# A change to a kernel

A Trainium2 kernel in raw Bass. Each change is traced through the code before it is run; then its result is given, and at the end why.

## The inputs

The reference program's inputs, by name, type and shape:

~~~text
L0_attn_x: float32 [4, 1024, 128]
L0_attn_ln_gamma: float32 [128]
L0_attn_ln_beta: float32 [128]
L0_attn_w_qkv: float32 [128, 384]
L0_attn_b_qkv: float32 [384]
L0_attn_w_out: float32 [128, 128]
L0_attn_b_out: float32 [128]
L0_ffn_Wg_s: float32 [256, 128]
L0_ffn_Wu_s: float32 [256, 128]
L0_ffn_Wd_s: float32 [128, 256]
L0_ffn_Wg: float32 [8, 256, 128]
L0_ffn_Wu: float32 [8, 256, 128]
L0_ffn_Wd: float32 [8, 128, 256]
L0_ffn_Wr: float32 [8, 128]
L0_ffn_rb: float32 [8]
L1_attn_Wq: float32 [2048, 128]
L1_attn_Wk: float32 [2048, 128]
L1_attn_Wv: float32 [2048, 128]
L1_attn_Wo: float32 [128, 2048]
L1_attn_lambda_q1: float32 [8, 128]
L1_attn_lambda_k1: float32 [8, 128]
L1_attn_lambda_q2: float32 [8, 128]
L1_attn_lambda_k2: float32 [8, 128]
L1_attn_rms_scale: float32 [256]
L1_ffn_w_gate: float32 [352, 128]
L1_ffn_w_up: float32 [352, 128]
L1_ffn_w_down: float32 [128, 352]
~~~

## The kernel

This version passes the check below. Parts that the changes do not touch are left out, as marked.

~~~python
import math
from contextlib import ExitStack
import numpy as np
import concourse.bass as bass
from concourse import mybir
F32 = mybir.dt.float32
F32R = mybir.dt.float32r
BF16 = mybir.dt.bfloat16
ALU = mybir.AluOpType
ACT = mybir.ActivationFunctionType
X = mybir.AxisListType.X
P = 128
EPS = 1e-5
BANK = 512
ds = bass.ds
def stepper(engine, semaphore, base=0):
# ... lines 17 to 24 left out
    engine.nop(nofuse=True)
def sbuf(nc, ctx, name, shape, dt=F32):
    return ctx.enter_context(nc.sbuf_tensor(name, shape, dt))
class Core:
    def __init__(self, nc, ctx, dram):
        self.nc, self.ctx, self.dram = nc, ctx, dram
        self.B, self.T, self.C = dram["x"].shape
        self.tiles = self.B * self.T // P
# ... lines 33 to 40 left out
        self.ps = ctx.enter_context(nc.psum_tensor("ps", [P, 8, BANK], F32))
# ... lines 42 to 44 left out
def semaphore(core, name):
    return core.ctx.enter_context(core.nc.semaphore(name))
class Norm:
    def __init__(self, core, ctx, name, n, groups=1):
        self.core, self.n = core, n
# ... lines 50 to 56 left out
def norm_moments(norm, dve, rows, use, group=0):
# ... lines 58 to 64 left out
def norm_rstd(norm, pool, use, group=0):
# ... lines 66 to 69 left out
    pool.tensor_tensor(norm.rstd[:, columns], norm.rstd[:, columns], norm.core.minus_half[:, 0:norm.n],
                       ALU.pow).then_inc(norm.inverse, 1)
# ... lines 72 to 80 left out
HEAD = 8
GROUP = 4
PARTS = 3
SCORE_PRODUCTS = ((0, 0), (1, 0), (2, 0), (0, 1), (1, 1), (0, 2))
STACK_HALF = 64
class Stacks:
    RING = 3
    LOADS = 2 * (PARTS + len(SCORE_PRODUCTS))
    def __init__(self, core, ctx, q_parts_dram, k_parts_dram, router):
        sb = lambda name, shape, dt=F32: sbuf(core.nc, ctx, name, shape, dt)
        self.k = sb("k_stacks", [P, self.RING, 2, core.T], BF16)
        self.q = sb("q_stacks", [P, self.RING, 2, core.T], BF16)
        self.v1 = sb("v_and_one", [P, self.RING, core.per_batch, GROUP, 32])
        pairs = GROUP * core.per_batch
        self.mx_half, self.mx = sb("maxima_of_halves", [P, 2, 2, 2, pairs // 2, 1]), sb("maxima", [P, pairs])
        self.neg_rest, self.neg_parts = sb("neg_max_rest", [pairs, P]), sb("neg_max_parts", [pairs, PARTS, P], BF16)
# ... lines 97 to 102 left out
        self.stored, self.third_part = semaphore(core, "qk_parts_stored"), semaphore(core, "qk_third_part")
        self.loaded = [semaphore(core, f"stack_loaded{r}") for r in range(self.RING)]
    def store(self, queue, b):
        heads = slice(b * GROUP * 4, (b + 1) * GROUP * 4)
        for which, dst in ((0, self.q_parts), (1, self.k_parts)):
            queue.wait_ge(self.third_part, 2 * b + which + 1)
            for part in range(PARTS):
                out = dst[part, heads] if which == 0 else dst[heads, part]
                queue.dma_start(out, self.parts[:, which, b, part, :]).then_inc(self.stored, 16)
    def load(self, queue, u, r, side):
        heads = ds(u * GROUP + 2 * side, 2)
        base = STACK_HALF * side
        row = base
        for n in range(PARTS, 0, -1):
            queue.dma_start(self.k[row:row + n * HEAD, r, :, :], self.kd[0:n * HEAD, heads]).then_inc(self.loaded[r], 16)
            row += n * HEAD
        for n, (_, part) in enumerate(SCORE_PRODUCTS):
            row = base + n * HEAD
            queue.dma_start(self.q[row:row + HEAD, r, :, :], self.qd[part, :, heads]).then_inc(self.loaded[r], 16)
def qkv_phase(core, v_units, o_units, stacks, padded_weights):
    nc, d, ps, PB, B = core.nc, core.dram, core.ps, core.per_batch, core.B
    C, T = core.C, core.T
    ONES = float(np.array([0x3F803F80], np.uint32).view(np.float32)[0])
    HT, QK, V = 0, 2, 6
    with ExitStack() as ctx:
        sb = lambda name, shape, dt=F32: sbuf(core.nc, ctx, name, shape, dt)
# ... lines 129 to 131 left out
        bv, bo = sb("b_v_rows", [P, C]), stacks.bo
        x_norm, u_norm = Norm(core, ctx, "x_norm", PB, B), Norm(core, ctx, "u_norm", PB, B)
        shift = sb("u_norm_shift", [P, B, PB])
        u, hn = stacks.u, v_units.rearrange("p u t c -> p (u t c)").rearrange("p (b t c) -> p b t c", b=B, c=C)
        hT = sb("hT", [P, 2, T])
        full = o_units.rearrange("p t u c -> p (t u c)").rearrange("p (w r t) -> p w r t", w=2, r=2)
        parts = stacks.parts = sb("qk_parts", [P, 2, B, PARTS, T], BF16)
        x_in = [semaphore(core, f"x_in{b}") for b in range(B)]
# ... lines 140 to 147 left out
        rest_made, third_part = semaphore(core, "qk_rest_made"), stacks.third_part
# ... lines 149 to 155 left out
        with nc.Block() as block:
            @block.sync
            def _(sp):
                rows = d["x"].rearrange("b (t p) c -> p b t c", p=P)
                for b in range(B):
# ... lines 161 to 163 left out
                stacks.store(sp, 0)
                sp.wait_ge(stacks.stored, 16 * 2 * PARTS)
                sp.wait_ge(stack_ones, 2 * stacks.RING)
                for side in range(2):
                    stacks.load(sp, 0, 0, side)
            @block.vector
            def _(dve):
# ... lines 171 to 191 left out
                def take_v(b):
                    dve.wait_ge(v_psum, b + 1)
                    v_rows = v_units[:, b * GROUP:(b + 1) * GROUP, :, :].rearrange("p g t c -> p t g c")
                    nc.vector.tensor_tensor(v_rows, ps[:, V:V + 2, :].rearrange("p k (t g c) -> p (k t) g c", g=GROUP, c=32),
                                            bv[:].rearrange("p (o g c) -> p o g c", o=1, g=GROUP).to_broadcast([P, PB, GROUP, 32]),
# ... lines 197 to 211 left out
                for b in range(B):
# ... lines 213 to 217 left out
            def _(pool):
# ... lines 219 to 224 left out
                pool.memset(stacks.v1[:], 0.0).then_inc(v1_zeroed, 1)
# ... lines 226 to 235 left out
                for b in range(B):
                    u_rstd(b)
                    if b + 2 < B:
                        norm_rstd(x_norm, pool, b + 2, b + 2)
                    if b == 0:
                        pool.wait_ge(v1_zeroed, 1)
                        pool.memset(stacks.v1[:, :, :, :, HEAD:HEAD + 1], 1.0).then_inc(v1_ones, 1)
                        pool.wait_ge(v1_ones, 1)
                        for r in range(stacks.RING):
                            for side in range(2):
                                row = STACK_HALF * side + 32
                                pool.memset(stacks.k[row:row + 32, r].bitcast(F32), ONES).then_inc(stack_ones, 1)
                                pool.wait_ge(stack_ones, 2 * r + side + 1)
            @block.scalar
            def _(act):
# ... lines 251 to 282 left out
                for b in range(B):
                    take_full(b)
                    if b + 1 < B:
                        take_hT(b + 1)
                    if b + 2 < B:
# ... lines 288 to 290 left out
            def _(pe):
# ... lines 292 to 302 left out
                for b in range(B):
                    pe.wait_ge(hT_ready, b + 1)
                    for which in range(2):
                        if b:
                            pe.wait_ge(qk_full, 2 * (b - 1) + which + 1)
                        for half in range(T // BANK):
                            ins = nc.tensor.matmul(ps[:, QK + 2 * which + half, :], w[:, which * C:(which + 1) * C],
                                                   hT[:, b % 2, half * BANK:(half + 1) * BANK], start=True, stop=True)
                        ins.then_inc(qk_psum, 1)
                    if b + 1 < B:
# ... lines 313 to 319 left out
def attention_phase(core, v_units, o_units, stacks, fp4_weights, router, expert_weights, later):
    nc, ps, PB, T = core.nc, core.ps, core.per_batch, core.T
    UNITS = core.B * 4
    RING = stacks.RING
    HALF = STACK_HALF
    NAT_ROWS = HEAD * len(SCORE_PRODUCTS)
    ROWS = NAT_ROWS + PARTS
    SCALE = 1.0 / math.sqrt(HEAD)
    HALVES = T // BANK
    QT = BANK // P
    PAIRS = GROUP * PB
    STEPS = HALVES * PB
    PT = 4
    S_RING, NAT, NAT_BUFS, PV = 3, 3, 2, 7
    ORDER = (0, 2, 1, 3)
    LAG = 2
    LOADS = stacks.LOADS
    EARLY = 7
    SPLIT = STEPS - 4
    cut = [EARLY + (PAIRS - EARLY) * k // SPLIT for k in range(SPLIT + 1)]
    jobs_at = [range(cut[k], cut[k + 1]) for k in range(SPLIT)] + [range(0, 1), range(1, 3), range(3, 5), range(5, EARLY)]
    def sequence(u):
        order = []
        for k in range(STEPS):
            if u + (1 if k < SPLIT else 2) < UNITS:
                order += [("max", j) for j in jobs_at[k]]
            if k == SPLIT and u + 1 < UNITS:
                order.append(("shift", 0))
            if k == LAG and u:
                order.append(("o", 1))
            if k == PB + LAG:
                order.append(("o", 0))
        return order
    first = [("max", j) for j in range(PAIRS)] + [("early", 0), ("shift", 0)] + [("early", j) for j in range(1, EARLY)]
    taken = {(-1, job): n for n, job in enumerate(first)}
    for u in range(UNITS):
# ... lines 356 to 361 stand in the diff
        sb = lambda name, shape, dt=F32: sbuf(core.nc, ctx, name, shape, dt)
        kst, qst, v1, loaded = stacks.k, stacks.q, stacks.v1, stacks.loaded
# ... lines 364 to 369 stand in the diff
        u_added = semaphore(core, "x_plus_u")
        shift_in = [semaphore(core, f"shift_loaded{r}") for r in range(RING)]
        nat_psum, nat_max = semaphore(core, "scores_by_query"), semaphore(core, "nat_free")
        mx_ready, shift = semaphore(core, "maxima_ready"), semaphore(core, "shift_steps")
# ... lines 374 to 380 stand in the diff
        last_turn = taken[UNITS - 2, ("shift", 0)]
        def units(engine, unit):
            for u in range(UNITS):
                unit(u, u // RING, u % RING, u % 2)
        def ahead(turn, r, n):
            return turn + (r + n) // RING, (r + n) % RING
        def exists(u):
            return u < UNITS
        def starts(u):
            return u == 0
        def rows_of(h):
            return HALF * (h // 2), h % 2
        def send_shift(sp, u, r):
            sp.wait_ge(shift, (u + 1) * PARTS)
            for part in range(PARTS):
                for side in range(2):
                    row = HALF * side + NAT_ROWS + part
                    sp.dma_start(qst[row:row + 1, r, :, :].rearrange("p h (t q) -> p (h t) q", q=P),
                                 neg_parts[side * PAIRS // 2:(side + 1) * PAIRS // 2, part, :]).then_inc(shift_in[r], 16)
        with nc.Block() as block:
            @block.sync
            def _(sp):
                for b in range(1, core.B):
                    stacks.store(sp, b)
                    if b < RING:
                        for side in range(2):
                            stacks.load(sp, b, b, side)
                sp.wait_ge(stacks.stored, 16 * 2 * PARTS * core.B)
                send_shift(sp, 0, 0)
                send_shift(sp, 1, 1)
                prefetch(sp, later)
                def unit(u, turn, r, odd):
                    if exists(u + 2) and not starts(u):
                        sp.wait_ge(s_psum, u * STEPS * GROUP)
                        for side in range(2):
                            stacks.load(sp, u + 2, (r + 2) % RING, side)
                    if exists(u + 1):
                        send_shift(sp, u + 1, (r + 1) % RING)
                for u in range(1, UNITS):
                    unit(u, u // RING, u % RING, u % 2)
            @block.gpsimd
            def _(pool):
                def copy_v(u):
                    if u >= RING:
                        pool.wait_ge(pv, (u - RING + 1) * STEPS + PV0)
                    pool.tensor_copy(v1[:, u % RING, :, :, 0:HEAD], v_units[:, u, :, :].rearrange(
# ... lines 427 to 436 stand in the diff
                pool.tensor_tensor(core.x[:], core.x[:], stacks.bo[:].rearrange("p (o c) -> p o c", o=1).to_broadcast(
                    [P, core.tiles, core.C]), ALU.add).then_inc(u_added, 1)
# ... lines 439 to 445 stand in the diff
                    if c < router.POOL_ROWS:
# ... lines 447 to 453 stand in the diff
                    taken_by(turn)
                    p, t, half = j // (2 * PB), j // 2 % PB, j % 2
                    bank = NAT + 2 * buf
# ... lines 457 to 463 stand in the diff
                    taken_by(turn)
                    if sent is not None:
                        dve.wait_ge(*sent)
                    m = ps[0:PAIRS, NAT + 2 * buf, 0:P]
                    nc.vector.tensor_scalar(neg_parts[:, 0, :], m, -1.0, None, ALU.mult).then_inc(shift, 1)
                    dve.wait_ge(shift, u * PARTS + 1)
# ... lines 470 to 480 stand in the diff
                def unit(u, turn, r, odd):
                    for k in range(STEPS):
                        if k == SPLIT and exists(u + 1):
                            join_halves(odd ^ 1, turn_of(u, odd, ("max", PAIRS - 1))[0])
                        if exists(u + (1 if k < SPLIT else 2)):
                            for j in jobs_at[k]:
# ... lines 487 to 495 stand in the diff
                            if c == 0:
                                dve.wait_ge(u_added, 2)
                            router.wait_oT(dve, c)
                            nc.vector.tensor_copy(router.oT[:, c % 2, :], ps[:, CHUNK_OT, :]).then_inc(router.oT_ready, 1)
                            router.add(dve, c, CHUNK_OUT)
                            if c == router.FRONT - 1:
                                dve.wait_ge(fp4_weights.arrived, 16 * len(fp4_weights.loads))
                                fp4_round(dve, fp4_rounder, stepper(dve, fp4_rounded), fp4_weights.w[:], fp4_weights.w[:])
                for j in range(PAIRS):
                    maximum(0, j, *turn_of(-1, 0, ("max", j)))
                join_halves(0, turn_of(-1, 0, ("max", PAIRS - 1))[0])
                maximum(1, 0, *turn_of(-1, 0, ("early", 0)))
                split_maxima(0, None, *turn_of(-1, 0, ("shift", 0)))
                for j in range(1, EARLY):
                    maximum(1, j, *turn_of(-1, 0, ("early", j)))
                units(dve, unit)
                divide_o(UNITS - 1, 1, *turn_of(UNITS, 0, ("o", 1)))
            @block.scalar
            def _(act):
                act.sem_inc(s_free, S0)
                def take_o(u, half, before):
                    act.wait_ge(pv, u * STEPS + (half + 1) * PB + PV0)
# ... lines 518 to 523 stand in the diff
                            before = (u - 1, odd ^ 1, ("o", 0))
                            take_o(u - 1, 1, turn_of(*before)[0])
                        if k == PB + LAG:
                            take_o(u, 0, None if starts(u) else turn_of(u, odd, ("o", 1))[0])
                        act.wait_ge(pv, u * STEPS + k + 1)
                        for i, h in enumerate(ORDER):
# ... lines 530 to 542 stand in the diff
                    for side in range(2):
                        rows = slice(HALF * side, HALF * side + NAT_ROWS)
                        ins = nc.tensor.matmul(ps[:, NAT + 2 * buf + side, :], qst[rows, r, p, t * P:(t + 1) * P],
                                               kst[rows, r, p, half * BANK:(half + 1) * BANK], start=True, stop=True)
                    ins.then_inc(nat_psum, 1)
                def transpose_maxima(u, turn, buf):
                    free_turn(turn)
                    pe.wait_ge(mx_ready, u + 1)
                    nc.tensor.transpose(ps[0:PAIRS, NAT + 2 * buf, 0:P], mx[:], core.ident[:]).then_inc(nat_psum, 1)
                def products_with_v(u, r, k, first=True, second=True):
                    half, kb = divmod(k, PB)
                    if first:
                        pe.wait_ge(s_free, u * STEPS * GROUP + (k + 1) * GROUP + S0)
                        if k == 0:
                            pe.wait_ge(v_ready, u + 1)
                        if kb == 0 and not (starts(u) and half == 0):
                            pe.wait_ge(oT_out, 2 * u + half)
                    queries = slice(0 if first else BANK // 2, BANK if second else BANK // 2)
                    for h in range(GROUP):
                        ins = nc.tensor.matmul(ps[32 * h:32 * h + 32, PV, queries], v1[:, r, kb, h, :], probs[:, k % PT, h, queries],
# ... lines 563 to 565 left out
                def transpose_o(u, half, turn, buf):
                    free_turn(turn)
                    pe.wait_ge(oT_out, 2 * u + half + 1)
                    for t in range(QT):
                        ins = nc.tensor.transpose(ps[:, NAT + 2 * buf, t * P:(t + 1) * P], oT[:, t * P:(t + 1) * P], core.ident[:])
                    ins.then_inc(nat_psum, 1)
                def unit(u, turn, r, odd):
                    pe.wait_ge(shift_in[r], 16 * 2 * PARTS * (turn + 1))
                    for k in range(STEPS):
                        half, kb = divmod(k, PB)
                        n = 1 if k < SPLIT else 2
                        jobs = list(jobs_at[k]) if exists(u + n) else []
                        if k == SPLIT and exists(u + 2):
                            next_turn, next_r = ahead(turn, r, 2)
                            pe.wait_ge(loaded[next_r], 16 * LOADS * (next_turn + 1))
                        late = k % PB == LAG
                        for i, h in enumerate(ORDER):
                            pe.wait_ge(s_free, u * STEPS * GROUP + k * GROUP + i + 1)
                            base, p = rows_of(h)
                            rows = slice(base, base + ROWS)
                            nc.tensor.matmul(ps[:, (r + k + i) % S_RING, :], kst[rows, r, p, kb * P:(kb + 1) * P],
                                             qst[rows, r, p, half * BANK:(half + 1) * BANK],
                                             start=True, stop=True).then_inc(s_psum, 1)
                            if i != 1:
                                for j in jobs[i // 2:i // 2 + 1] if i < 3 else jobs[2:]:
                                    scores_by_query((r + n) % RING, j, *turn_of(u, odd, ("max", j)))
                            part = (True, True) if late and i == 3 else (i == 1, i == 3)
                            if any(part) and not (late and i == 1):
                                if k >= LAG:
                                    products_with_v(u, r, k - LAG, *part)
                                elif not starts(u):
                                    products_with_v(u - 1, (r - 1) % RING, STEPS + k - LAG, *part)
                        if k == SPLIT and exists(u + 1):
                            transpose_maxima(u + 1, *turn_of(u, odd, ("shift", 0)))
                        if k == LAG and not starts(u):
                            transpose_o(u - 1, 1, *turn_of(u, odd, ("o", 1)))
                        if k == PB + LAG:
# ... lines 603 to 609 stand in the diff
                            router.project_o(pe, chunk_out[k], expert_weights.w_out, CHUNK_OUT, chunk_out[k] > 0)
                pe.wait_ge(loaded[0], 16 * LOADS)
                for j in range(PAIRS):
                    scores_by_query(0, j, *turn_of(-1, 0, ("max", j)))
                pe.wait_ge(loaded[1], 16 * LOADS)
                scores_by_query(1, 0, *turn_of(-1, 0, ("early", 0)))
                transpose_maxima(0, *turn_of(-1, 0, ("shift", 0)))
                for j in range(1, EARLY):
                    scores_by_query(1, j, *turn_of(-1, 0, ("early", j)))
                units(pe, unit)
                for k in range(STEPS - LAG, STEPS):
                    products_with_v(UNITS - 1, (UNITS - 1) % RING, k)
                transpose_o(UNITS - 1, 1, *turn_of(UNITS, 0, ("o", 1)))
class Router:
    TC = BANK // P
    SLOTS = 6
    FRONT = 6
    POOL_ROWS = 4
# ... lines 628 to 630 left out
        self.core, self.C = core, core.C
# ... lines 632 to 640 left out
        self.norm = Norm(self.core, ctx, "router", self.TC, self.CHUNKS)
# ... lines 642 to 649 left out
    def transpose_o(self, pe, c, o_units, bank, reused):
        b, half = divmod(c, 2)
        if reused:
            pe.wait_ge(self.oT_ready, c)
        for t in range(self.TC):
            ins = pe.transpose(self.core.ps[:, bank, self.tile(t)],
                               o_units[:, half * self.TC + t, b * GROUP:(b + 1) * GROUP, :].rearrange("p g c -> p (g c)"), self.core.ident[:])
# ... lines 657 to 664 left out
    def transpose_z(self, pe, c):
        if c < self.POOL_ROWS:
            pe.wait_ge(self.z_pool, c + 1)
        elif c in self.ACT_ROWS:
# ... lines 669 to 703 left out
    def take_zT(self, act, c, zb, zH):
# ... lines 705 to 707 left out
        act.copy(zb[:, c % 2, :], self.core.ps[:, self.z_bank(c), :]).then_inc(self.zb_ready, 1)
        act.copy(zH[:, c * BANK:(c + 1) * BANK], self.core.ps[:, self.z_bank(c), :]).then_inc(self.zH_done, 1)
# ... lines 710 to 725 left out
    def take_logits(self, dve, c, logits, rb):
        E = logits.shape[2]
        dve.wait_ge(self.lg_psum, c + 1)
        dve.tensor_tensor(logits[:, self.tiles(c), :], self.core.ps[:, self.LOGITS + c % 2, 0:self.TC * E].rearrange("p (t e) -> p t e", e=E),
                          rb[:].rearrange("p (o e) -> p o e", o=1).to_broadcast([P, self.TC, E]), ALU.add).then_inc(self.lg_done, 1)
    def deviation(self, pool, c):
        norm, shift = self.norm, self.shift[:, c, :]
# ... lines 733 to 744 left out
def router_phase(core, router, o_units, w, zH, zL, logits, wrT, rb, route, diff_weights):
    OT, OUT = 0, 2
    with ExitStack() as ctx:
        zb = sbuf(core.nc, ctx, "z_chunk_T", [P, 2, BANK])
        last = range(router.FRONT, router.CHUNKS)
        with core.nc.Block() as block:
            @block.tensor
            def _(pe):
                for c in last:
                    router.transpose_o(pe, c, o_units, OT + c % 2, False)
# ... lines 755 to 766 left out
            def _(act):
                for c in last:
                    router.wait_oT(act, c)
                    act.copy(router.oT[:, c % 2, :], core.ps[:, OT + c % 2, :]).then_inc(router.oT_ready, 1)
# ... lines 771 to 782 left out
            def _(dve):
                router.vector_rows(dve, 5)
                diff_weights.dots(dve)
                for n, c in enumerate(last):
# ... lines 787 to 808 left out
def transpose_jobs(core, name, arrived, loads, jobs):
    nc, ps = core.nc, core.ps
    BANKS = 8
    made = semaphore(core, name + "_transposed")
    out = [semaphore(core, name + "_copied_scalar"), semaphore(core, name + "_copied_vector")]
    steps, scalar, vector, last = [0, 0], [], [], []
    for n, (sources, dst, low) in enumerate(jobs):
# ... lines 816 to 821 left out
        elif n % 2 == 0:
# ... lines 823 to 832 left out
    with nc.Block() as block:
        @block.tensor
        def _(pe):
            if loads:
                pe.wait_ge(arrived, 16 * loads)
            for n, (sources, _dst, _low) in enumerate(jobs):
# ... lines 839 to 842 left out
                for i, src in enumerate(sources):
# ... lines 844 to 846 left out
        def _(act):
            for n in scalar:
                act.wait_ge(made, n + 1)
                nc.scalar.copy(jobs[n][1], bank(n)).then_inc(out[0], 1)
# ... lines 851 to 860 left out
class DifferentialRows:
    def __init__(self, core, ctx):
        self.core = core
        self.TC = BANK // P
        self.CHUNKS = core.tiles // self.TC
        sb = lambda name, shape, dt=F32: sbuf(core.nc, ctx, name, shape, dt)
        self.norm = Norm(core, ctx, "diff", self.TC, self.CHUNKS)
# ... lines 868 to 882 left out
        norm, tiles, shift = self.norm, self.tiles(c), self.shift[:, c, :]
# ... lines 884 to 905 left out
    def high(self, act, c):
        act.wait_ge(self.zT_psum, c + 1)
        self.core.nc.scalar.copy(self.zH[:, self.columns(c)], self.zT).then_inc(self.high_done, 1)
# ... lines 909 to 912 left out
class Route:
    GROUPS = 4
    def __init__(self, core, ctx, weight, logits):
        sb = lambda name, shape, dt=F32: sbuf(core.nc, ctx, name, shape, dt)
        N, E = core.tiles, logits.shape[2]
        self.core, self.weight, self.logits, self.E = core, weight, logits, E
# ... lines 919 to 936 left out
    def weights(self, dve, g):
# ... lines 938 to 942 left out
        for _ in range(2):
            step(dve.tensor_reduce(best, left, X, ALU.max))
            step(dve.tensor_tensor(eq, left, best.to_broadcast(wide), ALU.is_equal))
            step(dve.tensor_tensor(eq, eq, rank[:].to_broadcast(wide), ALU.mult))
            step(dve.tensor_reduce(best, eq, X, ALU.max))
            step(dve.tensor_tensor(hot, eq, best.to_broadcast(wide), ALU.is_equal))
# ... lines 949 to 954 left out
        E, I, _ = d["L0_ffn_Wg"].shape
# ... lines 956 to 971 left out
def experts_phase(core, raw, fp4, o_units, router, later, diff, diff_weights, maps):
    nc, d, ps, C = core.nc, core.dram, core.ps, core.C
    E, I, _ = d["L0_ffn_Wg"].shape
# ... lines 975 to 979 left out
    with ExitStack() as ctx:
        sb = lambda name, shape, dt=F32: sbuf(core.nc, ctx, name, shape, dt)
# ... lines 982 to 1000 left out
        router_phase(core, router, o_units, raw.w_out, zH, zL, logits, wrT, raw.rb, route, diff_weights)
# ... lines 1002 to 1008 left out
        job_at = {m: n for n, m in enumerate(job_slots)}
        choices = (NE + 5, 2 * NE + 5, 4 * NE + 5)
        assert len(job_slots) == len(diff_weights.jobs)
        with nc.Block() as block:
# ... lines 1013 to 1016 left out
            def _(pe):
                pe.sem_inc(y_psum, RING)
# ... lines 1019 to 1026 left out
                for c in range(CHUNKS):
                    for e in range(NE):
# ... lines 1029 to 1046 left out
                        if e == TRANSPOSES and c:
                            pe.wait_ge(diff_weights.taken, 1 + sum(m > slot for slot in job_slots))
# ... lines 1049 to 1069 left out
            def _(dve):
                dve.sem_inc(h_done, RING)
                dve.sem_inc(y_done, 1)
# ... lines 1073 to 1111 left out
class DifferentialWeights:
    INIT = 0.8 - 0.6 * math.exp(-0.3)
    BANK_USED = 7
    def __init__(self, core, ctx):
        d, C = core.dram, core.C
        H, DH = d["L1_attn_lambda_q1"].shape
        self.core, self.H, self.DH, self.C = core, H, DH, C
        sb = lambda name, shape: sbuf(core.nc, ctx, name, shape)
# ... lines 1120 to 1134 left out
        self.made, self.taken, self.Mh_ready = semaphore(core, "diff_w_psum"), semaphore(core, "diff_w_taken"), semaphore(core, "M_head_ready")
        self.jobs = [(self.maps, i) for i in range(H // 2)] + [(self.out_transposes, i) for i in range(H // 2)]
        self.jobs += [(self.projections, i) for i in range(H // 4)] + [(self.value_transposes, i) for i in range(H // 2)]
        self.ps = core.ps[:, self.BANK_USED, :]
    def place_projections(self, ctx):
        sb = lambda name, shape, dt=F32: sbuf(self.core.nc, ctx, name, shape, dt)
        C = self.C
# ... lines 1142 to 1155 left out
    def take_first_M(self, pool):
        pool.wait_ge(self.taken, 1 + self.H // 2)
        self.take_M(pool, 0, 0, 0)
    def place_lambda(self, ctx):
        sb = lambda name, shape: sbuf(self.core.nc, ctx, name, shape)
# ... lines 1161 to 1174 left out
    def negative(self, dve):
# ... lines 1176 to 1181 left out
        dve.tensor_copy(self.rep[:], lam[:].to_broadcast([self.H, P])).then_inc(self.steps, 1)
# ... lines 1183 to 1185 left out
    def take_lambda(self, dve):
        dve.wait_ge(self.lam_psum, 1)
        dve.tensor_copy(self.nlam[:], self.ps[:, 0:self.H]).then_inc(self.taken, 1)
    def produce(self, n, pe):
        if n == 0:
            pe.wait_ge(self.arrived, 16 * len(self.loads))
        pe.wait_ge(self.taken, n + 1)
# ... lines 1193 to 1200 left out
    def keep(self, n, to, source, act, scale=1.0):
        act.wait_ge(self.made, n + 1)
        act.mul(to, source, scale).then_inc(self.taken, 1)
# ... lines 1204 to 1216 left out
    def out_transposes(self, n, i, pe=None, act=None, dve=None):
# ... lines 1218 to 1220 left out
        if dve:
# ... lines 1222 to 1226 left out
            ins.then_inc(self.taken, 1)
# ... lines 1228 to 1243 left out
def differential_phase(core, raw, fp4, fp4_weights, rows, maps, out):
    nc, d, ps, PB, B, T, C = core.nc, core.dram, core.ps, core.per_batch, core.B, core.T, core.C
    H, DH = d["L1_attn_lambda_q1"].shape
    HALVES = T // BANK
    G = BANK // P
    T_BANK, F, UY, O = 4, 5, 6, 7
    with ExitStack() as ctx:
        sb = lambda name, shape, dt=F32: sbuf(core.nc, ctx, name, shape, dt)
        W, Wh, Mh, nlam = raw.W, raw.Wh, raw.Mh, raw.nlam
        zH, zL = (v.rearrange("p (b t) -> p b t", b=B) for v in (rows.zH, rows.zL))
        norm, diff_rows = rows.norm, rows
# ... lines 1255 to 1262 left out
        I, J = fp4.I, fp4.J
# ... lines 1264 to 1276 left out
        tail = LastTiles(core, ctx, fp4, f_norm, (B - 1) * PB)
# ... lines 1278 to 1286 left out
        Mh_ready, Wh_ready, z_split, DT_split = raw.Mh_ready, semaphore(core, "WG_head_ready"), semaphore(core, "z_tiles_split"), semaphore(core, "DT_low_ready")
# ... lines 1288 to 1295 left out
        S0, D0, DT0, DTP0, UP0, U0, Y0, YP0, O0, OP0, DL0 = 2, 2, 2, 3, 2, 1, 1, 1, 1, 5, 1
        def heads(engine, slot, finish):
            for it in range(B * H):
                last, own, next_head = divmod(it - 1, H), divmod(it, H), divmod(it + 1, H)
                for t in range(PB):
                    slot(it, it % 2, t, last if it else None, own, next_head if it + 1 < B * H else None, it >= FIRST, it > FIRST)
# ... lines 1302 to 1308 left out
        with nc.Block() as block:
            @block.tensor
            def _(pe):
                pe.wait_ge(f_padded, 1)
                for s, n in ((y_psum, YP0), (dt_psum, DTP0), (u_psum, UP0), (o_psum, OP0)):
                    pe.sem_inc(s, n)
                def make_y(it, parity, q, groups, z_batch):
                    half, m = divmod(q, 2)
# ... lines 1317 to 1321 left out
                    columns = slice(half * BANK, (half + 1) * BANK)
# ... lines 1323 to 1358 left out
                def fp4_turn(tile, turn):
                    pe.wait_ge(f_free, tile * TURNS + turn + 1)
                    if turn == TURN_Z:
                        pe.wait_ge(zs, (tile + 1) * Z_STEPS)
                        ins = nc.tensor.transpose(ps[:, F, 0:P], f_z4[:, 0, :], core.ident[:])
                    elif turn == TURN_GATE:
                        ins = nc.tensor.matmul(ps[:, F, 0:I], f_z4T[:], fp4.wg[:, 0:I], start=True, stop=True)
                    elif turn == TURN_UP:
                        ins = nc.tensor.matmul(ps[:, F, 0:I], f_z4T[:], fp4.wu[:, 0:I], start=True, stop=True)
                    elif turn == TURN_HT:
# ... lines 1369 to 1381 left out
                def slot(it, parity, t, last, own, next_head, starts, ends):
# ... lines 1383 to 1388 left out
                    for m in range(2):
# ... lines 1390 to 1394 left out
                        halves = [slice(c * BANK, (c + 1) * BANK) for c in range(HALVES)]
                        for c, keys in enumerate(halves):
# ... lines 1397 to 1400 left out
                        for c, keys in enumerate(halves):
# ... lines 1402 to 1425 left out
                def finish():
                    it = B * H
# ... lines 1428 to 1431 left out
                    pe.wait_ge(s_free, 2 * n + S0)
# ... lines 1433 to 1467 left out
            def _(act):
                for s, n in ((s_free, S0), (dt_out, DT0)):
                    act.sem_inc(s, n)
                def high_y(it, parity, q):
                    half, m = divmod(q, 2)
                    act.wait_ge(y_psum, it * 4 + q + 1 + YP0)
                    nc.scalar.copy(yH[:, m, half * BANK:(half + 1) * BANK], ps[:, y_bank(it, q), :]).then_inc(yH_ready, 1)
                def copy_DT(n, t, um, j):
# ... lines 1476 to 1478 left out
                    if j == 1:
                        act.wait_ge(DT_split, n + DL0)
                        nc.scalar.copy(raw.DT_whole[:], ps[:, T_BANK, :])
                    nc.scalar.copy((DT, DT_high)[j][:, t // G, :, (t % G) * P:(t % G + 1) * P],
                                   ps[:, T_BANK, :].rearrange("p (k q) -> p k q", q=P)).then_inc(dt_out, 1)
                def copy_u(um, g):
                    act.wait_ge(u_psum, um + 1 + UP0)
                    act.wait_ge(o_psum, um * G + 1)
                    nc.scalar.copy(uH[:, g, :], ps[:, UY, :]).then_inc(u_high, 1)
# ... lines 1488 to 1495 left out
                def fp4_turns(it, t, starts, ends):
                    if ends and t == 0:
                        tile = it - FIRST - 1
                        act.wait_ge(f_psum, tile * TURNS + TURN_Z + 1)
                        nc.scalar.copy(f_z4T[:], ps[:, F, 0:P]).then_inc(f_free, 1)
# ... lines 1501 to 1505 left out
                    if ends and t == 5:
                        tile = it - FIRST - 1
                        act.wait_ge(f_psum, tile * TURNS + TURN_HT + 1)
                        nc.scalar.copy(f_h4T[:], ps[:, F, 0:J * P]).then_inc(f_free, 1)
# ... lines 1510 to 1539 left out
                def finish():
                    it = B * H
# ... lines 1542 to 1570 left out
            def _(dve):
                nc.vector.memset(f_h4[:, :, I:], 0.0).then_inc(f_padded, 1)
                for s, n in ((D_ready, D0), (y_free, Y0), (u_free, U0), (o_free, O0), (f_free, 1)):
                    dve.sem_inc(s, n)
                def low_y(it, parity, q):
                    half, m = divmod(q, 2)
                    cols = slice(half * BANK, (half + 1) * BANK)
# ... lines 1578 to 1587 left out
                def combine(n, t, h):
                    dve.wait_ge(s_free, 2 * n + 2 + S0)
# ... lines 1590 to 1633 left out
                def fp4_scaled(buf, x, steps):
                    nc.vector.tensor_tensor(blocked(buf.scaled[:]), rows(x[:]), buf.inverse[:].to_broadcast(wide(buf)),
# ... lines 1636 to 1645 left out
                def fp4_out(buf, out, steps):
                    nc.vector.tensor_tensor(rows(out), blocked(buf.scaled[:]), buf.scale[:].to_broadcast(wide(buf)),
# ... lines 1648 to 1659 left out
                def start_tile(it, t):
# ... lines 1661 to 1664 left out
                    elif t == 6:
# ... lines 1666 to 1676 left out
                    elif t == 7:
# ... lines 1678 to 1687 left out
                def end_tile(it, t):
# ... lines 1689 to 1702 left out
                    elif t == 3:
# ... lines 1704 to 1713 left out
                    elif t == 6:
# ... lines 1715 to 1720 left out
                def slot(it, parity, t, last, own, next_head, starts, ends):
                    n = it * PB + t
                    dve.sem_inc(slot_begun, 1)
# ... lines 1724 to 1756 left out
                def finish():
                    it = B * H
                    n = (it - 1) * PB
                    add_last = lambda k: add(n + k, k, B - 1, k % G)
                    dve.sem_inc(slot_begun, 1)
# ... lines 1762 to 1807 left out
            def _(pool):
# ... lines 1809 to 1820 left out
                def weight(n, t):
# ... lines 1822 to 1827 left out
                    step(pool.tensor_tensor(root[:, c], mean[:, c], core.minus_half[:, 0:1], ALU.pow))
                    pool.tensor_tensor(root[:, c], root[:, c], inv[:, t, 0:1], ALU.mult).then_inc(weigh, 1)
                def tile_rstd(tile):
# ... lines 1831 to 1833 left out
                    pool.tensor_tensor(f_rstd[:], f_rstd[:], core.minus_half[:, 0:1], ALU.pow).then_inc(f_rsteps, 1)
# ... lines 1835 to 1849 left out
                def weights_of_two(n, t):
# ... lines 1851 to 1856 left out
                    step(pool.tensor_tensor(root[:, c], mean[:, c], core.minus_half[:, 0:2], ALU.pow))
# ... lines 1858 to 1870 left out
                pool.sem_inc(DT_split, DL0)
# ... lines 1872 to 1874 left out
            def _(sp):
                stored = semaphore(core, "x_stored")
                out_tiles = out.rearrange("b (t p) c -> p (b t) c", p=P)
                def store(first, n):
                    sp.dma_start(out_tiles[:, first:first + n, :], core.x[:, first:first + n, :]).then_inc(stored, 16)
# ... lines 1880 to 1888 left out
                sp.wait_ge(stored, 16 * (B - 1 + 1 + (PB - G) // 2))
# ... lines 1890 to 1895 left out
    def __init__(self, core, ctx, name, n, rows=1):
# ... lines 1897 to 1933 left out
        I = d["L1_ffn_w_gate"].shape[0]
# ... lines 1935 to 1948 left out
        I = core.dram["L1_ffn_w_gate"].shape[0]
        J = -(-I // P)
        self.I, self.J = I, J
# ... lines 1952 to 1956 left out
class LastTiles:
    def __init__(self, core, ctx, fp4, norm, first):
        self.core, self.fp4, self.first, self.norm = core, fp4, first, norm
# ... lines 1960 to 1962 left out
        I, J, C, G = fp4.I, fp4.J, core.C, self.G
        sb = lambda name, shape, dt=F32: sbuf(core.nc, ctx, name, shape, dt)
# ... lines 1965 to 2018 left out
    def copy_z(self, act, g):
        act.wait_ge(self.z_psum, g + 1)
        act.copy(self.z4T[:], self.core.ps[:, self.Z, :]).then_inc(self.zT_ready, 1)
# ... lines 2022 to 2027 left out
    def copy_h(self, act, n):
        act.wait_ge(self.h_psum, n + 1)
        act.copy(self.h4T[:, n % 2, :], self.core.ps[:, self.HT + n % 2, 0:self.fp4.J * P]).then_inc(self.hT_free, 1)
# ... lines 2031 to 2037 left out
        t, I = n % self.G, self.fp4.I
# ... lines 2039 to 2062 left out
def program(nc, args, out):
# ... lines 2064 to 2066 left out
    with ExitStack() as ctx:
        core = Core(nc, ctx, dram)
# ... lines 2069 to 2078 left out
        o_units = core.arena[:, units * core.per_batch * 32:].rearrange("p (t u c) -> p t u c", t=core.per_batch, c=32)
        q_parts = nc.dram_tensor("q_parts_dram", [PARTS, units * GROUP, HEAD, core.T], BF16, kind="Internal").ap()
        k_parts = nc.dram_tensor("k_parts_dram", [units * GROUP, PARTS, HEAD, core.T], BF16, kind="Internal").ap()
        expert_weights = ExpertWeights(core, ctx)
        with ExitStack() as attention:
            stacks = Stacks(core, attention, q_parts, k_parts, router)
# ... lines 2085 to 2105 left out
~~~

## The check

Each version is built for the chip and then run in the instruction-level simulator with its race detector on. The run must end, and the outputs must be finite and agree with the reference within bounds. A version can fail by a data race, a semaphore race, a deadlock, NaN or inf, wrong values, a read of memory that it has not written, or a refusal by the build. The simulator fills memory that was never written with NaN and refuses most reads of bytes that still belong to an earlier tile.

## Change 1, to the kernel above

~~~diff
--- before.py
+++ after.py
@@ -356,6 +356,10 @@
         for job in sequence(u):
             taken[u, job] = len(taken)
     taken[UNITS, ("o", 1)] = len(taken)
+    scalar_turns = sorted(t for (u, job), t in taken.items() if job[0] == "o" and u - job[1] < UNITS - 1)
+    scalar_done = {t: n + 1 for n, t in enumerate(scalar_turns)}
+    def vector_done(turn):
+        return turn + 1 - sum(t <= turn for t in scalar_turns)
     def turn_of(u, odd, job):
         return taken[u, job], taken[u, job] % NAT_BUFS
     with ExitStack() as ctx:
@@ -364,6 +368,10 @@
         probs = sb("probs", [P, PT, GROUP, BANK])
         oT = sb("oT", [P, BANK])
         recip = sb("recip", [P, HALVES, QT, GROUP, 1])
+        o_rows, o_inverse = sb("o_rows", [P, HALVES, QT * GROUP, HEAD + 1]), sb("o_inverse", [P, HALVES, QT * GROUP, 1])
+        minus_one = sb("minus_one", [P, QT * GROUP, 1])
+        o_copied, o_inverted, o_made = semaphore(core, "o_rows_copied"), semaphore(core, "o_inverse_ready"), semaphore(core, "o_rows_normed")
+        ones_set = semaphore(core, "minus_one_set")
         mx_half, mx, neg_rest, neg_parts = stacks.mx_half, stacks.mx, stacks.neg_rest, stacks.neg_parts
         fp4_rounder = Fp4Buffers(core, ctx, "fp4_weights", fp4_weights.n, 3)
         fp4_rounded = semaphore(core, "fp4_weights_rounded")
@@ -374,7 +382,7 @@
         s_psum, s_free = semaphore(core, "scores_by_key"), semaphore(core, "scores_free")
         pv, oT_out = semaphore(core, "probs_free"), semaphore(core, "oT_copied")
         norm, v_ready = semaphore(core, "o_norm_steps"), semaphore(core, "v_unit_ready")
-        S0, NAT0, PV0 = S_RING, NAT_BUFS, PT
+        S0, PV0 = S_RING, PT
         CHUNK_OT, CHUNK_OUT = NAT + 1, NAT + 3
         chunk_T = {2 * c: c for c in range(router.FRONT)}
         chunk_out = {2 * c + 1: c for c in range(router.FRONT)}
@@ -427,10 +435,21 @@
                         "p t (h d) -> p t h d", d=HEAD)).then_inc(v_ready, 1)
                 def lower_parts(u, turn):
                     pool.wait_ge(shift, u * PARTS + 1)
-                    pool.wait_ge(nat_max, turn + 1 + NAT0)
+                    pool.wait_ge(nat_max, vector_done(turn))
                     pool.tensor_copy(neg_parts[:, 1, :], neg_rest[:]).then_inc(shift, 1)
                     pool.wait_ge(shift, u * PARTS + 2)
                     pool.tensor_tensor(neg_parts[:, 2, :], neg_rest[:], neg_parts[:, 1, :], ALU.subtract).then_inc(shift, 1)
+                def normalize(u, half):
+                    n = 2 * u + half
+                    pool.wait_ge(o_copied, n + 1)
+                    pool.tensor_tensor(o_inverse[:, half], o_rows[:, half, :, HEAD:HEAD + 1], minus_one[:], ALU.pow).then_inc(o_inverted, 1)
+                    pool.wait_ge(o_inverted, n + 1)
+                    out = o_units[:, half * QT:(half + 1) * QT, u, :].rearrange("p t (h d) -> p t h d", d=HEAD)
+                    by_tile = lambda v: v.rearrange("p (t h) c -> p t h c", h=GROUP)
+                    pool.tensor_tensor(out, by_tile(o_rows[:, half, :, 0:HEAD]),
+                                       by_tile(o_inverse[:, half]).to_broadcast([P, QT, GROUP, HEAD]), ALU.mult).then_inc(o_made, 1)
+                pool.memset(minus_one[:], -1.0).then_inc(ones_set, 1)
+                pool.wait_ge(ones_set, 1)
                 copy_v(0)
                 pool.tensor_tensor(core.x[:], core.x[:], stacks.u[:], ALU.add).then_inc(u_added, 1)
                 pool.wait_ge(u_added, 1)
@@ -439,7 +458,11 @@
                 lower_parts(0, turn_of(-1, 0, ("shift", 0))[0])
                 for u in range(UNITS - 1):
                     copy_v(u + 1)
+                    if u:
+                        normalize(u - 1, 1)
                     lower_parts(u + 1, turn_of(u, u % 2, ("shift", 0))[0])
+                    normalize(u, 0)
+                normalize(UNITS - 2, 1)
                 pool.wait_ge(u_added, 2)
                 for c in range(router.FRONT):
                     router.deviation(pool, c)
@@ -447,7 +470,6 @@
                         router.pool_rows(pool, c)
             @block.vector
             def _(dve):
-                dve.sem_inc(nat_max, NAT0)
                 def taken_by(turn):
                     dve.wait_ge(nat_psum, turn + 1)
                 def maximum(own, j, turn, buf):
@@ -457,7 +479,7 @@
                     nc.vector.tensor_reduce(mx_half[:, own, half, :, p * PB + t, :], ps[:, bank:bank + 2, :],
                                             X, ALU.max).then_inc(nat_max, 1)
                 def join_halves(own, last):
-                    dve.wait_ge(nat_max, last + 1 + NAT0)
+                    dve.wait_ge(nat_max, vector_done(last))
                     flat = lambda half: mx_half[:, own, half].rearrange("p x j o -> p (x j o)")
                     nc.vector.tensor_tensor(mx[:], flat(0), flat(1), ALU.max).then_inc(mx_ready, 1)
                 def split_maxima(u, sent, turn, buf):
@@ -470,11 +492,10 @@
                     nc.vector.scalar_tensor_tensor(neg_rest[:], m, -1.0, neg_parts[:, 0, :],
                                                    ALU.mult, ALU.subtract).then_inc(nat_max, 1)
                 def divide_o(u, half, turn, buf):
-                    m = 2 * u + half
                     taken_by(turn)
                     o = ps[:, NAT + 2 * buf, :].rearrange("p (t h c) -> p t h c", t=QT, h=GROUP)
                     nc.vector.reciprocal(recip[:, half], o[:, :, :, HEAD:HEAD + 1]).then_inc(norm, 1)
-                    dve.wait_ge(norm, m + 1)
+                    dve.wait_ge(norm, half + 1)
                     out = o_units[:, half * QT:(half + 1) * QT, ds(u, 1), :].rearrange("p t o (h d) -> p (t o) h d", d=HEAD)
                     nc.vector.tensor_tensor(out, o[:, :, :, 0:HEAD], recip[:, half].to_broadcast([P, QT, GROUP, HEAD]),
                                             ALU.mult).then_inc(nat_max, 1)
@@ -487,9 +508,7 @@
                                 maximum(odd ^ (k < SPLIT), j, *turn_of(u, odd, ("max", j)))
                         if k == SPLIT and exists(u + 1):
                             split_maxima(u + 1, (shift_in[r], 16 * 2 * PARTS * (turn + 1)), *turn_of(u, odd, ("shift", 0)))
-                        if k == LAG and not starts(u):
-                            divide_o(u - 1, 1, *turn_of(u, odd, ("o", 1)))
-                        if k == PB + LAG:
+                        if k == PB + LAG and not exists(u + 1):
                             divide_o(u, 0, *turn_of(u, odd, ("o", 0)))
                         if k in chunk_out and not exists(u + 1):
                             c = chunk_out[k]
@@ -518,6 +537,13 @@
                     if before is not None:
                         act.wait_ge(nat_psum, before + 1)
                     nc.scalar.copy(oT[:], ps[:, PV, :]).then_inc(oT_out, 1)
+                def copy_o(u, half, turn, buf):
+                    n = 2 * u + half
+                    act.wait_ge(nat_psum, turn + 1)
+                    if n >= 2:
+                        act.wait_ge(o_made, n - 1)
+                    o = ps[:, NAT + 2 * buf, :].rearrange("p (x c) -> p x c", c=32)
+                    act.copy(o_rows[:, half], o[:, :, 0:HEAD + 1]).then_inc(o_copied, 1)
                 def unit(u, turn, r, odd):
                     for k in range(STEPS):
                         if k == LAG and not starts(u):
@@ -530,13 +556,21 @@
                             act.wait_ge(s_psum, u * STEPS * GROUP + k * GROUP + i + 1)
                             nc.scalar.activation(probs[:, k % PT, h, :], ps[:, (r + k + i) % S_RING, :], ACT.Exp,
                                                  scale=SCALE).then_inc(s_free, 1)
+                            if i == 0 and k == LAG + 1 and not starts(u):
+                                copy_o(u - 1, 1, *turn_of(u, odd, ("o", 1)))
+                            if i == 0 and k == PB + LAG + 1 and exists(u + 1):
+                                copy_o(u, 0, *turn_of(u, odd, ("o", 0)))
                 units(act, unit)
                 take_o(UNITS - 1, 1, turn_of(UNITS - 1, 0, ("o", 0))[0])
             @block.tensor
             def _(pe):
                 pe.sem_inc(pv, PV0)
                 def free_turn(turn):
-                    pe.wait_ge(nat_max, turn + 1)
+                    last = turn - NAT_BUFS
+                    if last in scalar_done:
+                        pe.wait_ge(o_copied, scalar_done[last])
+                    elif last >= 0:
+                        pe.wait_ge(nat_max, vector_done(last))
                 def scores_by_query(r, j, turn, buf):
                     p, t, half = j // (2 * PB), j // 2 % PB, j % 2
                     free_turn(turn)
@@ -603,7 +637,8 @@
                             transpose_o(u, 0, *turn_of(u, odd, ("o", 0)))
                         if k in chunk_T and not exists(u + 1):
                             if k == 0:
-                                pe.wait_ge(nat_max, last_turn + 1 + NAT0)
+                                pe.wait_ge(nat_max, vector_done(last_turn))
+                                pe.wait_ge(o_made, 2 * (UNITS - 4))
                                 pe.wait_ge(expert_weights.arrived, 16 * len(expert_weights.loads))
                             router.transpose_o(pe, chunk_T[k], o_units, CHUNK_OT, chunk_T[k] > 0)
                         if k in chunk_out and not exists(u + 1):
~~~

### Trace

1. Hunks in order.
- After `taken`: adds `scalar_turns`, `scalar_done` and `vector_done`, which split turns between two engines.
- Buffers: adds `o_rows`, `o_inverse`, `minus_one` and semaphores `o_copied`, `o_inverted`, `o_made`, `ones_set`.
- `NAT0` goes; the Pool waits on `nat_max` become `vector_done(turn)`.
- Pool: adds `normalize`, the `minus_one` memset, and three call sites.
- Vector: drops `sem_inc(nat_max, NAT0)`, keeps `divide_o` only for the last unit, and changes the `norm` wait to `half + 1`.
- Scalar: adds `copy_o` at k = LAG+1 and k = PB+LAG+1.
- PE: new `free_turn`; the k = 0 chunk wait gains `o_made`.

2. Sizes. The `hT` halves and `SPLIT` fit T = 1024: HALVES 2, PB 8, STEPS 16, SPLIT 12, PAIRS 32. `FRONT = 6` chunks use b = c // 2 = 0..2. With B = 4, UNITS = 16. The argument below is written for those numbers.

3. Which turns are scalar? The key (u, ("o", 1)) stands for unit u-1, and (u, ("o", 0)) for unit u. The filter `u - job[1] < UNITS - 1` keeps units 0 to 14, both halves: 30 turns. It excludes (15, o0) and (16, o1). Scalar copies (u-1, 1) for u = 1..15 and (u, 0) for u = 0..14: the same 30. Vector keeps (15, 0) through `not exists(u + 1)` and (15, 1) after its loop. The two sets agree.

4. Numbering. Turns grow as (0,o0), (1,o1), (1,o0), ..., so n = 2u + half follows turn order, and `scalar_done[t] = n + 1` is the value of `o_copied` after that copy. For (15, o1), n = 29 and the value is 30.

5. Vector counts. `nat_max` rises once per vector turn: from `maximum`, from the last op of `split_maxima`, and from `divide_o`. `vector_done(turn)` is turns up to `turn` minus the scalar ones. For the opening turns no scalar turn exists, so it equals turn + 1 with the old base of 2 removed. All users of `NAT0` shown (`lower_parts`, `join_halves`, the k = 0 wait, the vector `sem_inc`) are replaced.

6. `free_turn`: turn t uses buffer t % 2, so its earlier user is t-2. For t = 0, 1 there is no wait and no earlier user inside the block. If t-2 is scalar, PE waits for `o_copied`; else for `nat_max`. Does waiting on only one semaphore leave an older reader? Turn t-4 was waited for when t-2 was issued, so no. At the end, (15,o1) follows a `shift` turn and a max turn, both vector; (16,o1) has t-2 = (15,o1), scalar, waiting `o_copied` at 30. No bank is written while ACT or DVE still reads it.

7. Could ACT and PE wait on each other? In unit u at k = 2, scalar first runs `take_o(u-1, 1)`, needing `pv` = 16u + PV0, reached by PE at k = 1. PE issues `transpose_o` at the end of k = 2. Scalar reads it at k = 3 after the first exp, whose matmul PE issues before any k = 3 max job. At k = 3 a job at turn+2 needs `o_copied`, and scalar needs only that first matmul plus `o_made`. The k = 10/11 pair for half 0 has the same form.

8. The Pool side of that loop. `copy_o` n waits `o_made >= n - 1`, meaning normalizations through n-2. For (u,0), n-2 = (u-1,0), issued at the end of Pool iteration u-1, after `lower_parts(u)`, which is finished before PE enters unit u. For (u-1,1), n-2 = (u-2,1), issued earlier in iteration u-1. In iteration u Pool waits for `o_copied` = 2u (k = 3) before `lower_parts(u+1)`, whose `shift` comes from vector at k = 12. No cycle. `copy_v(u+2)` after `normalize(u,0)` is needed by PE only in unit u+1, k = 2.

9. The tail: `normalize(14, 1)` needs `o_copied` 30, scalar unit 15, k = 3. It now precedes `router.deviation`. Could vector in unit 15 need a deviation before k = 3? `u_added` 2 is issued before the loop. The bodies of `router.add` and `deviation` are left out; in the printed order PE at k = 2 needs only `oT_ready` 1, made by vector's copy before `add`.

10. Overwrites. `o_rows[:, half]` is rewritten by n after `o_made` n-1, so after the multiply of n-2. `o_inverse[:, half]` is rewritten on Pool by n; Pool waited for `o_copied` n+1, which scalar raised only after `o_made` n-1, so the older multiply has ended. The read of `o_inverse` follows `wait_ge(o_inverted, n + 1)`. `minus_one` is waited for through `ones_set`. These explicit waits matter.

11. Shapes. `o` is [128, 16, 32], sliced to [128, 16, 9], equal to `o_rows[:, half]`. Column HEAD = 8 is the ones column, so it holds the sum. The pow operands are all [128, 16, 1], SBUF, fp32; `norm_rstd` already issues this op on Pool, and exponent -1 gives the reciprocal. `by_tile` gives [128, 4, 4, 8]; the output slice of `o_units` at unit u is [128, 4, 4, 8], x = 4t + h on both sides. Pool sees no PSUM operand, which the Trainium skill's PSUM page forbids; the PSUM read sits on ScalarE, and the fp32 copy is legal.

12. Readers of `o_units`. In this block only `router.transpose_o` reads it, chunks 0..5, units 0..11. `o_made >= 2 * (UNITS - 4)` = 24 covers n = 0..23, exactly those. Pool reaches 24 in iteration 12, before it needs anything from unit 15. Later writes (units 12 to 15) touch other columns, by Pool and by vector disjointly. Later chunks run in another Block.

13. Chunk banks: NAT+1 and NAT+3. Only max turns touch these second banks; all end by `last_turn`, and `vector_done(last_turn)` waits for them. The o turns use NAT or NAT+2.

14. `norm`: now two increments, from (15,0) then (15,1); the waits of 1 and 2 match. Removing the vector division drops no guard other than those replaced: `mx`, `neg_parts` and `shift_in` keep their own waits.

15. Space: 1152 + 128 + 64 = 1344 bytes per partition and four semaphores. The total cannot be formed, and the growth is small.

16. Weighing: no fault found. The riskiest new access is scalar's rewrite of `o_rows[:, half]`, closed by `act.wait_ge(o_made, n - 1)`; next is PE's read of `o_units`, closed by `pe.wait_ge(o_made, 2 * (UNITS - 4))`. What remains is the unseen space total and router bodies. The forecast is a pass.

Verdict before the run: it passes the check (chance of passing: 88 in 100).

### Result

The version failed with a data race.

~~~text
RaceCondition: Single-core race (core 0)
READ(qk_parts) without proper synchronization with prior op WRITE(minus_one) which is Pool instruction #42, but this READ is only synchronized with Pool instructions through #41. The current op is SDMA packets on HWDGE queue of SP (qSPDynamicHW) engines 0,1,2,3,4,5,6,7,8,9,10,11,12,13,14,15 (#85 on engine 0).
Prior Instruction I-1081 :  PL Memset out=[dt.float32@minus_one_set:[[16, 128], [1, 16]]] mode=Const constant=3212836864  update:S[minus_one_set]++1
Current Instruction I-694 :  SP DMACopy out=[dt.bfloat16@q_parts_dram_set+1441792:[[1024, 128], [1, 1024]]] in=[dt.bfloat16@qk_parts_set+11264:[[24576, 128], [1, 1024]]] queue=qSPDynamicHW mode=Copy oob_is_err=True cce_op=AluOpType.bypass single_packet=False ant_dge_precooked=True  update:S[qk_parts_stored]+=16
~~~

## Trying a fix

The message pairs Pool instruction #42, the memset of `minus_one` to -1.0, with an SP DMA (#85 on engine 0) that reads `qk_parts`. Offset 11264 is 11 * 1024, so b = 3, part 2, `which` 0: a store issued in the attention block by `stacks.store(sp, b)`. `qk_parts` belongs to the closed stack of `qkv_phase`, so `minus_one` can take its bytes while stores of b = 1 to 3 still read them. Change 1's `pool.memset(minus_one[:], -1.0)` opens the Pool stream with no wait on `stored`. `probs`, `oT`, `o_rows` and `o_inverse` are first written behind `shift_in`, which SP raises only after `stored` reaches 384. Pool must wait for that count. Before the unit loop, the wait holds back neither `copy_v(0)` nor `lower_parts(0, ...)`.

~~~diff
--- before.py
+++ after.py
@@ -449,6 +449,4 @@
                     pool.tensor_tensor(out, by_tile(o_rows[:, half, :, 0:HEAD]),
                                        by_tile(o_inverse[:, half]).to_broadcast([P, QT, GROUP, HEAD]), ALU.mult).then_inc(o_made, 1)
-                pool.memset(minus_one[:], -1.0).then_inc(ones_set, 1)
-                pool.wait_ge(ones_set, 1)
                 copy_v(0)
                 pool.tensor_tensor(core.x[:], core.x[:], stacks.u[:], ALU.add).then_inc(u_added, 1)
@@ -457,4 +455,7 @@
                     [P, core.tiles, core.C]), ALU.add).then_inc(u_added, 1)
                 lower_parts(0, turn_of(-1, 0, ("shift", 0))[0])
+                pool.wait_ge(stacks.stored, 16 * 2 * PARTS * core.B)
+                pool.memset(minus_one[:], -1.0).then_inc(ones_set, 1)
+                pool.wait_ge(ones_set, 1)
                 for u in range(UNITS - 1):
                     copy_v(u + 1)
~~~

The count 16 * 2 * 3 * 4 = 384 is the full total of all stores, so every read of `qk_parts` has ended before the memset. No printed store or load ahead of that total waits on Pool in this block, and PE's unit 0 needs the same total through `shift_in[0]`, so no cycle appears. `ones_set` still precedes the first `normalize`. The remaining risk is a second fault hidden behind this early one, in the router's left-out bodies or the new turn counts. Chance of passing: 85 in 100.

The patched version passed the check.

The run confirms that the race is gone and that no second fault showed; the patched version was not run on a chip. The patch cures the fault and keeps the whole change, but `copy_v(1)` and later Pool work now wait for the last store. "Pool must wait for that count" is too strong: a memset behind `pool.wait_ge(o_copied, n + 1)` would follow it through `shift_in`. The increments of `third_part`, on which `stacks.store` waits, stand in left-out lines; that they need no later Pool work rests on the passing run.

## Why change 1 failed

The deciding rule comes from the message and the Trainium skill's page "Trainium Architecture — The Big Picture": unsynchronized access to the same memory is a real hazard, so a write that reuses bytes must be ordered after a DMA's last read of the old data in them. Before the change, `sp.wait_ge(stacks.stored, 16 * 2 * PARTS * core.B)` ahead of `send_shift(sp, 0, 0)`, with PE's `shift_in` wait, protected `probs` and `oT`. A chip could store -1.0 bits as query parts (not run).

The trace in hindsight. The forecast of a pass was wrong. Step 10 closed the new buffer with "`minus_one` is waited for through `ones_set`", which orders only its later reader, the `pow`. It assumed that the bytes were free when the memset ran. Step 15 added up the new tensors' 1344 bytes but never asked whose bytes they take. Step 16 then named scalar's rewrite of `o_rows[:, half]` as the riskiest new access and left the memset out of what remained.

Two printed places showed the risk: `stacks.parts = sb("qk_parts", ...)` under `qkv_phase`'s own `ExitStack`, and `stacks.store(sp, b)` in the attention block, which reads `self.parts` after that stack has closed. Asking which new write could start before `stored` is complete singles out the memset: `o_rows` is first written by scalar in unit 0 at k = 11, behind exps that depend on PE's `shift_in` wait, and `o_inverse` follows it. The patched version passed with only the memset and its wait moved behind `stored`.

Step 8 also misstates a unit: `copy_v(u + 2)` is needed at `v_ready` u + 3, which PE awaits for unit u + 2 at k = 2, not unit u + 1. That slip leaves its conclusion standing.

To carry over. When a change adds a tensor that can take the bytes of a closed stack, check whether any engine or DMA still uses the old tensor, including DMAs issued only in the later phase. The first write of the new tensor must be ordered after the last of those uses.
